# A change to a kernel

A Trainium2 kernel in raw Bass for eight cores. Each change is traced through the code before it is run; then its result is given, and at the end why.

## The inputs

The reference program's inputs, by name, type and shape, before any split over the cores:

~~~text
L0_attn_x: float32 [2, 2048, 256]
L0_attn_wq: float32 [256, 256]
L0_attn_bq: float32 [256]
L0_attn_wu: float32 [256, 256]
L0_attn_bu: float32 [256]
L0_ffn_ln_gamma: float32 [256]
L0_ffn_ln_beta: float32 [256]
L0_ffn_fc1_q: int32 [256, 1024]
L0_ffn_fc1_scales: float32 [2, 1024]
L0_ffn_fc1_bias: float32 [1024]
L0_ffn_fc2_q: int32 [1024, 256]
L0_ffn_fc2_scales: float32 [8, 256]
L0_ffn_fc2_bias: float32 [256]
~~~

## The kernel

This version passes the check below. Parts that the changes do not touch are left out, as marked.

~~~python
from contextlib import ExitStack
import numpy as np
import concourse.bass as bass
import concourse.mybir as mybir
F32 = mybir.dt.float32
F32R = mybir.dt.float32r
I32 = mybir.dt.int32
ALU = mybir.AluOpType
ACT = mybir.ActivationFunctionType
AX = mybir.AxisListType
NCORES = 8
P = 128
EMB = 256
HD = 16
CH = EMB // HD
ROWS = 512
GROUPS = ROWS // P
EH = EMB // P
PLACES = CH // EH
F = 1024
FC = F // P
EPS = 1e-5
SCALE = float(EMB) ** -0.5
BOUND_LIMIT = 60.0
EXACT_INTEGER = 4096.0
LARGEST_EXP = 85.0
RSQRT_GUESS = float(0x5F3759DF + 0x40000000 - 0x00400000)
QT = 512
QS = P * CH // QT
VW = 32
K_ROWS = 4 * HD
COPIES = P // K_ROWS
LATER = GROUPS - 1
WARM = (34, 6, 6, 18)
HIDDEN_STEPS = 6
REST_STEPS = 10
RING = 6
SCORE_SLOTS = 3
CHUNKS = GROUPS * CH
HALVES = 2 * CHUNKS
NEWTON = 3
TURN_X, PROJECT_Q, ROWS_Q, TURN_H, TOP, FC1, FC2 = 0, 2, 4, 6, 8, 9, 9 + EH * FC
SIDE = FC2 + EH * FC
PROJECT_FROM = 4
FIRST_SIDE = 2
FULL_PERIODS = range(1, 14)
def pe_order():
    steps, half, t = [(range(0, SCORE_SLOTS), False, range(0), False)], SCORE_SLOTS, 0
    for period in range(-(-CHUNKS // 3)):
        full = period in FULL_PERIODS
        for halves, before, chunks, behind in ((2, full, 1, True), (3, full, 2, False), (1, False, 0, not full)):
            steps.append((range(half, min(half + halves, HALVES)), before, range(t, min(t + chunks, CHUNKS)), behind))
            half, t = steps[-1][0].stop, steps[-1][2].stop
    return steps
STEPS = pe_order()
def side_order():
    places, unit, projected = {}, 0, 0
    for i, (halves, before, chunks, behind) in enumerate(STEPS):
        for behind_chunks, wanted, weighed in ((False, before, chunks.start), (True, behind, chunks.stop)):
            g, c = divmod(weighed - 1, CH)
            if not wanted or weighed <= FIRST_SIDE or weighed - 1 >= CHUNKS - 1 or (c < 1 and g) or c > CH - 2:
                continue
            if projected < g and c >= PROJECT_FROM:
                places[i, behind_chunks] = ("project", projected), weighed - 1, halves.stop - 1
                projected += 1
            elif unit < SIDE:
                places[i, behind_chunks] = unit, weighed - 1, halves.stop - 1
                unit += 1
    assert unit == SIDE and projected == GROUPS - 1
    return places
SIDE_PLACES = side_order()
SIDE_AT = {unit: weighed for unit, weighed, _ in SIDE_PLACES.values() if unit in range(SIDE)}
SCORED_AT = {unit: half for unit, _, half in SIDE_PLACES.values()}
ORDER_OF_SIDES = [unit for unit, _, _ in SIDE_PLACES.values()]
SIDES_BEFORE_PROJECT = [ORDER_OF_SIDES.index(("project", g)) - g for g in range(GROUPS - 1)]
HEAD_OF_SIDE = [(SIDE_AT[n] - 1) // CH for n in range(SIDE)]
WEIGHED_BEFORE = {n: chunks.start for halves, _, chunks, _ in STEPS for n in halves}
for n in range(RING, HALVES):
    assert (n - RING) // 2 < WEIGHED_BEFORE[n]
def build_program():
    nc = bass.Bass("TRN2", target_bir_lowering=False, num_devices=NCORES)
    def dram(name, shape, dt=F32, kind="ExternalInput"):
        return nc.dram_tensor(name, shape, dt, kind=kind).ap()
    n_columns = 5 * EH + FC + FC * EH + EH * FC
    x_rows = dram("x_rows", [GROUPS, P, EMB])
    x_cols = dram("x_cols", [EH, P, ROWS])
    wq_t = dram("wq_t", [P, EH, EMB])
    wu_t = dram("wu_t", [P, EH, EMB])
    fc1_q = dram("fc1_q", [P, EH * F], I32)
    fc2_q = dram("fc2_q", [P, FC * EMB], I32)
    columns = dram("columns", [P, n_columns])
    bq_row = dram("bq_row", [1, EMB])
    out_cols = dram("out_cols", [EH, P, ROWS], kind="ExternalOutput")
    with ExitStack() as ctx:
        def sb(name, shape, dt=F32):
            return ctx.enter_context(nc.sbuf_tensor(name, shape, dt))
        def sem(name):
            return ctx.enter_context(nc.semaphore(name))
        with ExitStack() as early:
            w1_again = early.enter_context(nc.sbuf_tensor("w1_again", [P, EH * F], I32))
            w2_again = early.enter_context(nc.sbuf_tensor("w2_again", [P, FC * EMB], I32))
            w_lo = early.enter_context(nc.sbuf_tensor("w_lo", [P, FC * EMB], F32R))
            w1_int = early.enter_context(nc.sbuf_tensor("w1_int", [P, EH * F], I32))
            w2_int = early.enter_context(nc.sbuf_tensor("w2_int", [P, FC * EMB], I32))
            key_rows = early.enter_context(nc.sbuf_tensor("key_rows", [P, CH, 2 * COPIES, 2, HD], F32R))
            query_rows = early.enter_context(nc.sbuf_tensor("query_rows", [P, CH, 2, 2, HD], F32R))
            q0_hi = early.enter_context(nc.sbuf_tensor("q0_hi", [P, CH, HD], F32R))
            q0_lo = early.enter_context(nc.sbuf_tensor("q0_lo", [P, CH, HD], F32R))
        ring = sb("ring", [P, RING, 2 * QT])
        y_hi = sb("y_hi", [P, FC, ROWS], F32R)
        y_lo = sb("y_lo", [P, FC, ROWS], F32R)
        keys = sb("keys", [P, GROUPS, CH, P], F32R)
        queries = sb("queries", [P, GROUPS, PLACES, P], F32R)
        values = sb("values", [P, GROUPS, CH, VW])
        x_in = sb("x_in", [P, GROUPS, EMB])
        xT = sb("xT", [P, EH, ROWS])
        xn = sb("xn", [P, GROUPS, EMB])
        hn = sb("hn", [P, GROUPS, EMB])
        xnT = sb("xnT", [P, EH, ROWS])
        hT = sb("hT", [P, EH, ROWS])
        hT_hi = sb("hT_hi", [P, EH, ROWS], F32R)
        hT_lo = sb("hT_lo", [P, EH, ROWS], F32R)
        wq_sb = sb("wq_sb", [P, EH, EMB])
        wu_sb = sb("wu_sb", [P, EH, EMB])
        w1_hi = sb("w1_hi", [P, EH * F], F32R)
        w2_hi = sb("w2_hi", [P, FC * EMB], F32R)
        cols = sb("cols", [P, n_columns])
        bq_sb = sb("bq_sb", [1, EMB])
        q_hi = sb("q_hi", [P, LATER, EH, P], F32R)
        q_lo = sb("q_lo", [P, LATER, EH, P], F32R)
        q_cols = sb("q_cols", [P, LATER, EH, P])
        own_diag = sb("own_diag", [P, LATER, P])
        q_sq = sb("q_sq", [P, GROUPS, EMB])
        y_pre = sb("y_pre", [P, 3, ROWS])
        u = sb("u", [P, EH, ROWS])
        b2_half = sb("b2_half", [P, EH])
        s2_quarter = sb("s2_quarter", [P, EH, FC])
        ident = sb("ident", [P, P])
        ones = sb("ones", [P, P])
        ones_r = sb("ones_r", [2, P], F32R)
        warm_exp = sb("warm_exp", [P, 1])
        stats = sb("stats", [P, GROUPS, 6])
        ln_mv = sb("ln_mv", [P, GROUPS, 2])
        ln_half = sb("ln_half", [P, GROUPS])
        ln_rstd = sb("ln_rstd", [P, GROUPS])
        ln_tmp = sb("ln_tmp", [P, GROUPS])
        length2 = sb("length2", [P, GROUPS, CH])
        own_top = sb("own_top", [P, GROUPS])
        head_top = sb("head_top", [P, GROUPS])
        shift = sb("shift", [P, GROUPS])
        w_top = sb("w_top", [P, 2])
        excess = sb("excess", [P, 3])
        excess_top = sb("excess_top", [P, 1])
        excess_all = sb("excess_all", [1, 1])
        wide = sb("wide", [1, 1], I32)
        rden = sb("rden", [P, QT // VW])
        res = sb("res", [P, 2, EH, P])
        acc_T = sb("acc_T", [P, QT])
        attn = sb("attn", [P, EH, P])
        attn_T = sb("attn_T", [P, EH, P])
        y_tanh = [x_in[:, 2 * b:2 * b + 2, :].rearrange("p g e -> p (g e)") for b in range(2)]
        y = [xn[:, 2 * b:2 * b + 2, :].rearrange("p g e -> p (g e)") for b in range(2)]
        s_cols = hT[:, :, :].rearrange("p h n -> p (h n)").rearrange("p (g h n) -> p g h n", h=EH, n=P)
        half_max = q_hi[:, 0, 0, :].bitcast(F32).rearrange("p (t h) -> p t h", h=2)
        row_max = q_hi[:, 0, 1, 0:CHUNKS].bitcast(F32)
        neg = q_hi[0:CHUNKS, 1, 0, :].bitcast(F32)
        neg_hi = q_lo[0:CHUNKS, 0, 0, :]
        neg_lo = q_lo[0:CHUNKS, 0, 1, :]
        gate = hn[:, :, :].rearrange("p g e -> p (g e)").rearrange("p (h n) -> p h n", h=EH)
        gate_den = q_sq[:, :, :].rearrange("p g e -> p (g e)").rearrange("p (h n) -> p h n", h=EH)
        at = 0
        def column(n):
            nonlocal at
            at += n
            return cols[:, at - n:at]
        bq_c, bu_c, gamma_c, beta_c, b2_c = (column(EH) for _ in range(5))
        b1_c = column(FC)
        s1_c = column(FC * EH).rearrange("p (f k) -> p f k", k=EH)
        s2_c = column(EH * FC)
        scores_ps = ctx.enter_context(nc.psum_tensor("scores", [P, SCORE_SLOTS * 2 * QT], F32))
        accs_ps = ctx.enter_context(nc.psum_tensor("accs", [P, 2 * QT], F32))
        score_ps = [scores_ps[:, i * 2 * QT:(i + 1) * 2 * QT] for i in range(SCORE_SLOTS)]
        acc_ps = [accs_ps[:, 0:QT], accs_ps[:, QT:2 * QT]]
        bank = [scores_ps[:, i * QT:(i + 1) * QT] for i in range(2 * SCORE_SLOTS)]
        x_loaded = [sem(f"x_loaded{g}") for g in range(GROUPS)]
        wq_loaded = sem("wq_loaded")
        cols_loaded = sem("cols_loaded")
        w_loaded = [sem("w1_loaded"), sem("w2_loaded")]
        late_loaded = sem("late_loaded")
        bq_loaded = sem("bq_loaded")
        ident_ready = sem("ident_ready")
        ones_ready = sem("ones_ready")
        ones_r_ready = sem("ones_r_ready")
        value_ones_ready = sem("value_ones_ready")
        ln_step = [sem("ln_first_step"), sem("ln_rest_step"), sem("ln_h_step")]
        xn_ready = [sem("xn_first_ready"), sem("xn_rest_ready")]
        hn_ready = sem("hn_ready")
        x0_turned = sem("x0_turned")
        xnT_ready = [sem("xnT_first_ready"), sem("xnT_rest_ready")]
        q0_in_psum = sem("q0_in_psum")
        q0_hi_ready = sem("q0_hi_ready")
        q0_lo_ready = sem("q0_lo_ready")
        key_hi_spread = sem("key_hi_spread")
        key_lo_spread = sem("key_lo_spread")
        query_hi_spread = sem("query_hi_spread")
        query_lo_spread = sem("query_lo_spread")
        query_bank_turned = sem("query_bank_turned")
        key_bank_turned = sem("key_bank_turned")
        queries0_ready = sem("queries0_ready")
        keys0_ready = sem("keys0_ready")
        q_cols_ready = sem("q_cols_ready")
        q_hi_ready = sem("q_hi_ready")
        q_lo_ready = sem("q_lo_ready")
        stacked = [None] + [sem(f"stacked{g}") for g in range(1, GROUPS)]
        q_sq_ready = sem("q_sq_ready")
        values_ready = sem("values_ready")
        length2_ready = sem("length2_ready")
        own_top_ready = sem("own_top_ready")
        own_diag_ready = sem("own_diag_ready")
        tops_in_psum = sem("tops_in_psum")
        head_top_ready = sem("head_top_ready")
        shift_ready = sem("shift_ready")
        neg_ready = sem("neg_ready")
        neg_whole_ready = sem("neg_whole_ready")
        shift_stacked = sem("shift_stacked")
        hT_hi_ready = sem("hT_hi_ready")
        hT_lo_ready = sem("hT_lo_ready")
        w_hi_ready = sem("w_hi_ready")
        w_lo_ready = sem("w_lo_ready")
        side_in_psum = sem("side_in_psum")
        side_free = sem("side_free")
        y_tanh_ready = sem("y_tanh_ready")
        y_ready = sem("y_ready")
        y_hi_ready = sem("y_hi_ready")
        y_lo_ready = sem("y_lo_ready")
        halves_ready = sem("halves_ready")
        u_seeded = sem("u_seeded")
        clamped_ready = sem("clamped_ready")
        exp_u_ready = sem("exp_u_ready")
        gate_den_ready = sem("gate_den_ready")
        gate_rec_ready = sem("gate_rec_ready")
        gate_ready = sem("gate_ready")
        excess_ready = sem("excess_ready")
        check_in_psum = sem("check_in_psum")
        wide_ready = sem("wide_ready")
        scored = sem("scored")
        exped = sem("exped")
        pv_done = sem("pv_done")
        acc_turned = sem("acc_turned")
        rden_ready = sem("rden_ready")
        attn_ready = sem("attn_ready")
        attn_T_ready = sem("attn_T_ready")
        s_in_psum = sem("s_in_psum")
        s_saved = sem("s_saved")
        gated = sem("gated")
        res_ready = sem("res_ready")
# ... lines 257 to 263 left out
        PARTS = [slice(0, 1), slice(1, GROUPS)]
        def rows_of(g):
            return slice(g * P, (g + 1) * P)
        def rows_of_part(n):
            return slice(PARTS[n].start * P, PARTS[n].stop * P)
        def side_count(again, n):
            return SIDE + n - FC1 + 1 if again else n + 1
        def group_count(again, g):
            return again * GROUPS + g
        def shift_rows(g):
            return (y_hi if g < 2 else y_lo)[0:2, (g % 2) * FC // 2:(g % 2 + 1) * FC // 2, :]\
                .rearrange("r f n -> r (f n)").rearrange("r (c b n) -> r b c n", b=COPIES, n=P)
        STACKS = 2 * COPIES * 4
        def s_place(g, h):
            return acc_ps[g % 2][:, h * P:(h + 1) * P] if g < GROUPS - 1 else bank[h][:, 0:P]
# ... lines 279 to 282 left out
        def _(sp):
# ... lines 284 to 293 left out
            def stack(g, part, key_place, query_place):
                flat = part[:, g - 1, :, :].bitcast(F32)
                for copy in range(COPIES):
                    for place in key_place:
                        start = copy * K_ROWS + place * HD
                        sp.dma_start(keys[start:start + HD, g, :, :].bitcast(F32)
                                     .rearrange("d (c h) n -> d c (h n)", h=EH),
                                     flat.rearrange("p h n -> p (h n)")).then_inc(stacked[g], 16)
                    for place in query_place:
                        start = copy * K_ROWS + place * HD
                        sp.dma_start(queries[start:start + HD, g, :, :].bitcast(F32), flat[:, copy, :])\
                            .then_inc(stacked[g], 16)
# ... lines 306 to 310 left out
            def store(again):
                for g in range(GROUPS):
                    if g < GROUPS - 1:
                        sp.wait_ge(res_ready, again * (GROUPS - 1) + g + 1)
                    else:
                        sp.wait_ge(last_res_ready, EH * (again + 1))
                    sp.dma_start(out_cols[:, :, rows_of(g)].rearrange("h p n -> p h n"), res[:, g % 2, :, :])\
                        .then_inc(stored[g % 2], 16)
            def stack_shift(row, tile):
                for half, shifts in enumerate((y_hi, y_lo)):
                    sp.dma_start(shifts[row:row + 1, :, :].bitcast(F32).rearrange("p f n -> p (f n)"),
                                 tile[half * CHUNKS // 2:(half + 1) * CHUNKS // 2, :].bitcast(F32)).then_inc(shift_stacked, 16)
            store(0)
            sp.wait_ge(wide_ready, 1)
# ... lines 325 to 337 left out
        def _(pool):
# ... lines 339 to 346 left out
            def square(g):
                pool.wait_ge(values_ready, g + 1)
                pool.tensor_tensor(q_sq[:, g, :].rearrange("p (c d) -> p c d", d=HD), values[:, g, :, 0:HD],
                                   values[:, g, :, 0:HD], ALU.mult).then_inc(q_sq_ready, 1)
            def round_weights(n):
                pool.wait_ge(w_loaded[n], 16)
                pool.tensor_scalar((w1_hi, w2_hi)[n][:, :], (w1_int, w2_int)[n][:, :], -128.0, 1.0,
                                   ALU.add, ALU.mult).then_inc(w_hi_ready, 1)
# ... lines 355 to 358 left out
            def split_q(h):
                pool.wait_ge(q_cols_ready, h + 1)
                pool.tensor_scalar(q_hi[:, :, h, :], q_cols[:, :, h, :], 1.0, 0.0, ALU.mult, ALU.add).then_inc(q_hi_ready, 1)
                pool.wait_ge(q_hi_ready, h + 1)
                pool.tensor_tensor(q_lo[:, :, h, :], q_cols[:, :, h, :], q_hi[:, :, h, :].bitcast(F32), ALU.subtract)\
                    .then_inc(q_lo_ready, 1)
# ... lines 365 to 369 left out
            for h in range(EH):
                pool.wait_ge(side_free, side_count(0, TURN_H + h))
                pool.tensor_scalar(hT_hi[:, h, :], hT[:, h, :], 1.0, 0.0, ALU.mult, ALU.add).then_inc(hT_hi_ready, 1)
                pool.wait_ge(hT_hi_ready, h + 1)
# ... lines 374 to 392 left out
            def finish(again):
                for g in range(GROUPS - 1):
                    n = group_count(again, g)
                    pool.wait_ge(s_saved, EH * (n + 1))
                    if again * 2 + g >= 2:
                        pool.wait_ge(stored[g % 2], 16 * (again * 2 + g // 2))
                    pool.tensor_tensor(res[:, g % 2, :, :], s_cols[:, g, :, :], gate[:, :, rows_of(g)], ALU.mult)\
                        .then_inc(gated, 1)
                    pool.wait_ge(gated, again * (GROUPS - 1) + g + 1)
                    pool.tensor_tensor(res[:, g % 2, :, :], res[:, g % 2, :, :], xT[:, :, rows_of(g)], ALU.add)\
                        .then_inc(res_ready, 1)
# ... lines 404 to 414 left out
        def _(act):
# ... lines 416 to 430 left out
            def tanh(again, f):
                n = again * FC + f
                act.wait_ge(side_free, side_count(again, FC1 + EH * f + EH - 1))
                if n >= 2:
                    act.wait_ge(y_ready, n - 1)
                act.activation(y_tanh[f % 2], y_pre[:, f % 3, :], ACT.Tanh, scale=0.5).then_inc(y_tanh_ready, 1)
            def exp_u(again, h):
                act.wait_ge(clamped_ready, again * EH + h + 1)
                act.activation(gate_den[:, h, :], gate_den[:, h, :], ACT.Exp, scale=-1.0).then_inc(exp_u_ready, 1)
            def exponential(again, n):
                g = n // (2 * CH)
                if not again and n % (2 * CH) == 0:
                    act.wait_ge(shift_ready, min(g, 1) + 1)
                act.wait_ge(scored, again * HALVES + n + 1)
                act.activation(ring[:, n % RING, :], score_ps[n % SCORE_SLOTS], ACT.Exp,
                               bias=0.0 if again else shift[:, g:g + 1], scale=SCALE).then_inc(exped, 1)
            for n in range(HALVES):
                exponential(0, n)
                for f in range(FC):
# ... lines 450 to 456 left out
            with act.If(is_wide):
                for f in range(FC):
                    tanh(1, f)
                for h in range(EH):
                    exp_u(1, h)
                for n in range(HALVES):
                    exponential(1, n)
        @block.vector
        def _(dve):
            def layer_norm(src, dst, groups, step, loaded, done):
                count = 0
                def link(ins):
                    nonlocal count
                    count += 1
                    ins.then_inc(step, 1)
# ... lines 472 to 508 left out
            def save_values(g, source):
                return dve.tensor_copy(values[:, g, :, 0:HD].rearrange("p (c h) d -> p h c d", h=EH),
                                       source.rearrange("p (h d c) -> p h c d", h=EH, d=HD))
            def lengths(g):
                dve.wait_ge(q_sq_ready, g + 1)
                dve.tensor_reduce(length2[:, g, :], q_sq[:, g, :].rearrange("p (c d) -> p c d", d=HD), AX.X, ALU.add)\
                    .then_inc(length2_ready, 1)
            def own_tops(first, last):
                dve.wait_ge(length2_ready, last)
                dve.tensor_reduce(own_top[:, first:last], length2[:, first:last, :], AX.X, ALU.max).then_inc(own_top_ready, 1)
                dve.wait_ge(own_top_ready, min(first, 1) + 1)
                for g in range(first, last):
                    dve.tensor_scalar(own_diag[:, max(g - 1, 0), :], ident[:, :], own_top[:, g:g + 1], None, ALU.mult)\
                        .then_inc(own_diag_ready, 1)
            def head_shifts(first, last, source):
                dve.tensor_reduce(head_top[:, first:last], source.rearrange("p (g n) -> p g n", n=P), AX.X, ALU.max)\
                    .then_inc(head_top_ready, 1)
                dve.wait_ge(head_top_ready, min(first, 1) + 1)
                dve.tensor_scalar(shift[:, first:last], head_top[:, first:last], -SCALE, None, ALU.mult)\
                    .then_inc(shift_ready, 1)
# ... lines 529 to 547 left out
            def save_keys0(i):
                dve.wait_ge(key_bank_turned, i + 1)
                dve.tensor_copy(keys[:, 0, i * 4:(i + 1) * 4, :].rearrange("p c n -> p (c n)"), key_bank[i])\
                    .then_inc(keys0_ready, 1)
# ... lines 552 to 565 left out
            def bank_of(again, n):
                return acc_ps[1 if again else (HEAD_OF_SIDE[n] + 1) % 2]
            def turn_h(h):
                n = TURN_H + h
                dve.wait_ge(side_in_psum, n + 1)
                dve.tensor_scalar(hT[:, h, :], bank_of(0, n), gamma_c[:, h:h + 1], beta_c[:, h:h + 1],
                                  ALU.mult, ALU.add).then_inc(side_free, 1)
            def fc1_sum(again, f, k):
                n, m = FC1 + EH * f + k, again * FC + f
                dve.wait_ge(side_in_psum, side_count(again, n))
                pre = y_pre[:, f % 3, :]
                if k == 0:
                    if m >= 3:
                        dve.wait_ge(y_ready, m - 2)
                    dve.tensor_scalar(pre, bank_of(again, n), s1_c[:, f, 0:1], b1_c[:, f:f + 1], ALU.mult, ALU.add)\
                        .then_inc(side_free, 1)
                else:
                    dve.wait_ge(side_free, side_count(again, n - 1))
                    dve.scalar_tensor_tensor(out=pre, in0=bank_of(again, n), scalar=s1_c[:, f, 1:2], in1=pre,
                                             op0=ALU.mult, op1=ALU.add).then_inc(side_free, 1)
            def hidden(again, f):
                m = again * FC + f
                dve.wait_ge(y_tanh_ready, m + 1)
                if m >= 2:
                    dve.wait_ge(y_lo_ready, m - 1)
                dve.scalar_tensor_tensor(out=y[f % 2], in0=y_tanh[f % 2], scalar=1.0, in1=y_pre[:, f % 3, :],
                                         op0=ALU.add, op1=ALU.mult).then_inc(y_ready, 1)
            def seed_u(again):
                dve.wait_ge(halves_ready, 2)
                dve.wait_ge(xnT_ready[0], 1)
                dve.wait_ge(xnT_ready[1], EH)
                for h in range(EH):
                    dve.tensor_scalar(u[:, h, :], xnT[:, h, :], b2_half[:, h:h + 1], None, ALU.add).then_inc(u_seeded, 1)
            def add_z(again, h, f):
                n = FC2 + FC * h + f
                dve.wait_ge(side_in_psum, side_count(again, n))
                if f == 0:
                    dve.wait_ge(u_seeded, EH * (again + 1))
                else:
                    dve.wait_ge(side_free, side_count(again, n - 1))
                dve.scalar_tensor_tensor(out=u[:, h, :], in0=bank_of(again, n), scalar=s2_quarter[:, h, f:f + 1],
                                         in1=u[:, h, :], op0=ALU.mult, op1=ALU.add).then_inc(side_free, 1)
            def clamp_u(again, h):
                dve.wait_ge(side_free, side_count(again, FC2 + FC * (h + 1) - 1))
                dve.tensor_scalar(gate_den[:, h, :], u[:, h, :], LARGEST_EXP, -LARGEST_EXP, ALU.min, ALU.max)\
                    .then_inc(clamped_ready, 1)
            def gate_reciprocal(again, h, g):
                dve.wait_ge(gate_den_ready, again * EH + h + 1)
                dve.reciprocal(gate[:, h, rows_of(g)], gate_den[:, h, rows_of(g)]).then_inc(gate_rec_ready, 1)
# ... lines 615 to 642 left out
            def save_s(again, g):
# ... lines 644 to 651 left out
                for h in range(EH):
                    dve.wait_ge(s_in_psum, EH * n + h + 1)
                    s_part, bias = s_place(g, h), bu_c[:, h:h + 1]
                    if g < GROUPS - 1:
                        dve.tensor_scalar(s_cols[:, g, h, :], s_part, bias, None, ALU.add).then_inc(s_saved, 1)
                    else:
                        dve.scalar_tensor_tensor(out=s_cols[:, g, h, :], in0=s_part, scalar=bias, in1=gate[:, h, rows_of(g)],
                                                 op0=ALU.add, op1=ALU.mult).then_inc(s_saved, 1)
                if g == GROUPS - 1:
                    for h in range(EH):
                        dve.wait_ge(s_saved, EH * n + h + 1)
                        dve.tensor_tensor(res[:, g % 2, h, :], s_cols[:, g, h, :], xT[:, h, rows_of(g)], ALU.add)\
                            .then_inc(last_res_ready, 1)
            def excesses(part):
                if part < 2:
                    dve.wait_ge(w_hi_ready, part + 1)
                    dve.tensor_reduce(w_top[:, part:part + 1], (w1_hi, w2_hi)[part][:, :].bitcast(F32), AX.X, ALU.max,
                                      apply_absolute_value=True).then_inc(excess_ready, 1)
                    return
                dve.wait_ge(length2_ready, GROUPS)
# ... lines 672 to 678 left out
            def side(n):
                if n < PROJECT_Q:
# ... lines 681 to 683 left out
                    dve.wait_ge(xnT_ready[1], h + 1)
                    dve.sem_inc(side_free, 1)
                elif n < ROWS_Q:
                    h = n - PROJECT_Q
# ... lines 688 to 690 left out
                    dve.wait_ge(q_cols_ready, h + 1)
                    dve.sem_inc(side_free, 1)
                elif n < TURN_H:
                    groups = (1, 2) if n == ROWS_Q else (3,)
# ... lines 695 to 697 left out
                    dve.wait_ge(values_ready, groups[-1] + 1)
                    dve.sem_inc(side_free, 1)
                elif n < TOP:
                    turn_h(n - TURN_H)
# ... lines 702 to 705 left out
                elif n == TOP:
                    dve.wait_ge(side_in_psum, n + 1)
                    head_shifts(1, GROUPS, bank_of(0, n)[:, 0:LATER * P])
                    dve.wait_ge(shift_ready, 2)
                    dve.sem_inc(side_free, 1)
                elif n < FC2:
                    fc1_sum(0, *divmod(n - FC1, EH))
# ... lines 713 to 724 left out
                if n >= FC2 and (n - FC2 + 1) % FC == 0:
                    clamp_u(0, (n - FC2) // FC)
            def side_at(i, behind):
                if (i, behind) in SIDE_PLACES:
                    what = SIDE_PLACES[i, behind][0]
                    if what in range(SIDE):
                        side(what)
                    else:
                        save_s(0, what[1])
            for i, (_, _, chunks, _) in enumerate(STEPS):
                side_at(i, False)
                for t in chunks:
                    g, c = divmod(t, CH)
                    if c == CH - 1 and g < GROUPS - 1:
# ... lines 739 to 743 left out
                    for q in range(GROUPS):
                        if t == SIDE_AT[FC2 + FC] + 2 + q:
                            gate_reciprocal(0, 0, q)
                        if t == SIDE_AT[SIDE - 1] + 2:
                            gate_reciprocal(0, 1, q)
                side_at(i, True)
            normalise(0, GROUPS - 1)
            dve.wait_ge(check_in_psum, 1)
# ... lines 752 to 757 left out
            with dve.If(is_wide):
                def rest_of_weights(n):
                    dve.wait_ge(w_loaded[n], 32)
                    dve.scalar_tensor_tensor(out=w_lo[:, :], in0=(w1_again, w2_again)[n][:, :], scalar=-128.0,
                                             in1=(w1_hi, w2_hi)[n][:, :].bitcast(F32), op0=ALU.add, op1=ALU.subtract)\
                        .then_inc(w_lo_ready, 1)
# ... lines 764 to 774 left out
                for h in range(EH):
                    for g in range(GROUPS):
                        gate_reciprocal(1, h, g)
                for t in range(CHUNKS):
                    for h in range(2):
                        dve.wait_ge(rowmax_scored, 2 * t + h + 1)
                        dve.tensor_reduce(half_max[:, t, h:h + 1], score_ps[h][:, :], AX.X, ALU.max)\
                            .then_inc(rowmax_reduced, 1)
                dve.wait_ge(rowmax_reduced, 2 * CHUNKS)
                dve.tensor_reduce(row_max[:, :], half_max[:, :, :], AX.X, ALU.max).then_inc(row_max_ready, 1)
                dve.wait_ge(row_max_turned, 1)
                dve.tensor_scalar(neg_hi[:, :], score_ps[2][0:CHUNKS, 0:P], -1.0, None, ALU.mult).then_inc(neg_ready, 1)
                dve.tensor_scalar(neg[:, :], score_ps[2][0:CHUNKS, 0:P], -1.0, None, ALU.mult).then_inc(row_max_turned, 1)
                dve.wait_ge(row_max_turned, 2)
                dve.wait_ge(neg_ready, 1)
# ... lines 790 to 794 left out
        def _(pe):
            def turn_q(g, place):
                for h in range(EH):
                    mm = pe.transpose(place[:, h * P:(h + 1) * P], q_cols[:, g - 1, h, :], ident[:, :])
                return mm
            def keep_warm(place, times):
                for _ in range(times):
                    pe.transpose(place[:, 0:P], ident[:, :], ident[:, :])
            def turn_queries0(i):
                for c in range(4 * i, 4 * i + 4):
                    mm = pe.transpose(query_bank[i][:, (c % 4) * P:(c % 4 + 1) * P], query_rows[:, 2 * c:2 * c + 2, :, :, :]
                                      .bitcast(F32).rearrange("p c l r d -> p (c l r d)"), ident[:, :])
                mm.then_inc(query_bank_turned, 1)
            def turn_keys0(i):
                for t in range(4 * i, 4 * i + 4):
                    mm = pe.transpose(key_bank[i][:, (t % 4) * P:(t % 4 + 1) * P], key_rows[:, t, :, :, :].bitcast(F32)
                                      .rearrange("p r l d -> p (r l d)"), ident[:, :])
                mm.then_inc(key_bank_turned, 1)
            def head_tops(first, last, place):
                mm = pe.matmul(place, ones[:, :], own_diag[:, 0:last - first, :].rearrange("p g n -> p (g n)"),
                               start=True, stop=True)
                return mm
            pe.wait_ge(ident_ready, 2)
            keep_warm(accs_ps, WARM[0])
            pe.wait_ge(xn_ready[0], 1)
            for h in range(EH):
                mm = pe.transpose(x0_ps[:, h * P:(h + 1) * P], xn[:, 0, h * P:(h + 1) * P], ident[:, :])
            mm.then_inc(x0_turned, 1)
            pe.wait_ge(ones_ready, 1)
            pe.wait_ge(bq_loaded, 16)
            pe.matmul(q0_ps, ones[0:1, :], bq_sb[:, :], start=True, stop=False)
            keep_warm(accs_ps, WARM[1])
            pe.wait_ge(wq_loaded, 16)
            pe.wait_ge(xnT_ready[0], 1)
            for k in range(EH):
                mm = pe.matmul(q0_ps, xnT[:, k, rows_of(0)], wq_sb[:, k, :], start=False, stop=(k == EH - 1))
            mm.then_inc(q0_in_psum, 1)
            keep_warm(accs_ps, WARM[2])
            pe.wait_ge(key_hi_spread, 1)
            pe.wait_ge(key_lo_spread, 1)
            turn_keys0(0)
            pe.wait_ge(query_hi_spread, 1)
            pe.wait_ge(query_lo_spread, 1)
            turn_queries0(0)
            turn_queries0(1)
            pe.wait_ge(own_diag_ready, 1)
            head_tops(0, 1, top0_ps).then_inc(tops_in_psum, 1)
            turn_keys0(1)
            def side(again, n):
                place = acc_ps[1 if again else (HEAD_OF_SIDE[n] + 1) % 2]
                done = side_count(again, n)
                if not again and HEAD_OF_SIDE[n]:
                    g = HEAD_OF_SIDE[n]
                    if HEAD_OF_SIDE[n - 1] < g:
                        pe.wait_ge(acc_turned, EH * g)
                    if n == SIDES_BEFORE_PROJECT[g - 1]:
                        pe.wait_ge(s_saved, EH * g)
                def side_is_free():
                    if n:
                        pe.wait_ge(side_free, done - 1)
                if again:
                    w1, w2 = [w_lo, w_lo, w1_hi, w1_hi], [w_lo, w_lo, w2_hi, w2_hi]
                    parts = [1, 0, 1, 0]
                else:
                    w1, w2, parts = [w1_hi] * 2, [w2_hi] * 2, [1, 0]
                if n < PROJECT_Q:
                    h = n - TURN_X
                    if n == 0:
                        pe.wait_ge(keys0_ready, 4)
                    pe.wait_ge(xn_ready[1], LATER)
                    side_is_free()
                    for i in range(LATER):
                        mm = pe.transpose(place[:, i * P:(i + 1) * P], xn[:, 1 + i, h * P:(h + 1) * P], ident[:, :])
                elif n < ROWS_Q:
                    h = n - PROJECT_Q
                    pe.wait_ge(xnT_ready[1], EH)
                    side_is_free()
                    for k in range(EH):
                        mm = pe.matmul(place[:, 0:LATER * P], wq_sb[:, k, h * P:(h + 1) * P], xnT[:, k, rows_of_part(1)],
                                       start=(k == 0), stop=(k == EH - 1))
                elif n < TURN_H:
                    pe.wait_ge(q_cols_ready, EH)
                    side_is_free()
                    for i, g in enumerate((1, 2) if n == ROWS_Q else (3,)):
                        mm = turn_q(g, place[:, i * EMB:(i + 1) * EMB])
                elif n < TOP:
                    h = n - TURN_H
                    pe.wait_ge(hn_ready, GROUPS)
                    side_is_free()
                    for g in range(GROUPS):
                        mm = pe.transpose(place[:, g * P:(g + 1) * P], hn[:, g, h * P:(h + 1) * P], ident[:, :])
                elif n == TOP:
                    pe.wait_ge(own_diag_ready, GROUPS)
                    side_is_free()
                    mm = head_tops(1, GROUPS, place[:, 0:LATER * P])
                elif n < FC2:
                    f, k = divmod(n - FC1, EH)
                    if n == FC1:
                        pe.wait_ge(hT_hi_ready, EH)
                        pe.wait_ge(hT_lo_ready, EH)
                        pe.wait_ge(w_hi_ready, 1)
                    side_is_free()
                    for i, (w, lo) in enumerate(zip(w1, parts)):
                        mm = pe.matmul(place, w[:, k * F + f * P:k * F + (f + 1) * P], (hT_hi, hT_lo)[lo][:, k, :],
                                       start=(i == 0), stop=(i == len(parts) - 1))
                else:
                    h, f = divmod(n - FC2, FC)
                    if n == FC2:
                        pe.wait_ge(w_hi_ready, 2)
                    pe.wait_ge(y_hi_ready, again * FC + f + 1)
                    pe.wait_ge(y_lo_ready, again * FC + f + 1)
                    side_is_free()
                    for i, (w, lo) in enumerate(zip(w2, parts)):
                        mm = pe.matmul(place, w[:, f * EMB + h * P:f * EMB + (h + 1) * P], (y_hi, y_lo)[lo][:, f, :],
                                       start=(i == 0), stop=(i == len(parts) - 1))
                mm.then_inc(side_in_psum, 1)
            def score(target, t, h, shifted):
                g, c = divmod(t, CH)
                for b in range(COPIES):
                    half = slice(b * K_ROWS, (b + 1) * K_ROWS)
                    mm = pe.matmul(target[:, b * QT:(b + 1) * QT], keys[half, g, c, :],
                                   queries[half, g, 4 * h:4 * h + 4, :].rearrange("p c n -> p (c n)"),
                                   start=True, stop=not shifted)
                if shifted:
                    for b in range(COPIES):
                        mm = pe.matmul(target[:, b * QT:(b + 1) * QT], ones_r[:, :], shift_rows(g)[:, b, 4 * h:4 * h + 4, :],
                                       start=False, stop=True)
                return mm
            def score_half(again, n):
                t, h = divmod(n, 2)
                g, c = divmod(t, CH)
                if not again and g == 0:
                    if c % 4 == 0 and h == 0:
                        pe.wait_ge(keys0_ready, c // 4 + 1)
                    if t == 0:
                        pe.wait_ge(queries0_ready, h + 1)
                    if n == 1:
                        pe.wait_ge(head_top_ready, 1)
                elif not again and c == 0 and h == 0:
                    pe.wait_ge(stacked[g], 16 * STACKS)
                if n >= SCORE_SLOTS:
                    pe.wait_ge(exped, again * HALVES + n - SCORE_SLOTS + 1)
                score(score_ps[n % SCORE_SLOTS], t, h, again).then_inc(scored, 1)
            def weigh(again, t):
                g, c = divmod(t, CH)
                if c == 0:
                    if not again:
                        pe.wait_ge(values_ready, g + 1)
                        if g == 0:
                            pe.wait_ge(value_ones_ready, 1)
                            pe.wait_ge(keys0_ready, CH // 4)
                        pe.wait_ge(side_free, len([n for n in SIDE_AT if SIDE_AT[n] <= t]))
                    n = group_count(again, g)
                    if n >= 2:
                        pe.wait_ge(s_saved, EH * (n - 1))
                pe.wait_ge(exped, again * HALVES + 2 * t + 2)
                for q in range(QS):
                    mm = pe.matmul(acc_ps[g % 2][q * VW:(q + 1) * VW, :], values[:, g, c, :],
                                   ring[:, (2 * t + q // 2) % RING, q % 2 * QT:(q % 2 + 1) * QT], start=(c == 0), stop=(c == CH - 1),
                                   skip_group_check=True)
                if c == CH - 1:
                    mm.then_inc(pv_done, 1)
            def project(again, g):
                pe.wait_ge(late_loaded, 32)
                n = group_count(again, g)
                if g < GROUPS - 1:
                    if not again:
                        pe.wait_ge(side_free, SIDES_BEFORE_PROJECT[g])
                    pe.wait_ge(attn_T_ready, EH * (n + 1))
                    for h in range(EH):
                        for k in range(EH):
                            mm = pe.matmul(s_place(g, h), wu_sb[:, k, h * P:(h + 1) * P], attn_T[:, k, :],
                                           start=(k == 0), stop=(k == EH - 1))
                    mm.then_inc(s_in_psum, EH)
                else:
                    for k in range(EH):
                        pe.wait_ge(attn_T_ready, EH * n + k + 1)
                        for h in range(EH):
                            mm = pe.matmul(s_place(g, h), wu_sb[:, k, h * P:(h + 1) * P], attn_T[:, k, :],
                                           start=(k == 0), stop=(k == EH - 1))
                            if k == EH - 1:
                                mm.then_inc(s_in_psum, 1)
            def side_at(again, i, behind):
                if (i, behind) in SIDE_PLACES:
                    what = SIDE_PLACES[i, behind][0]
                    if what not in range(SIDE):
                        project(again, what[1])
                    elif not again:
                        side(again, what)
            def attention(again):
                for i, (halves, _, chunks, _) in enumerate(STEPS):
                    for n in halves:
                        score_half(again, n)
                        if n == 1 and not again:
                            turn_keys0(2)
                            pe.wait_ge(keys0_ready, 2)
                            turn_keys0(3)
                    side_at(again, i, False)
                    for t in chunks:
                        weigh(again, t)
                    side_at(again, i, True)
                if not again:
                    pe.wait_ge(excess_ready, 6)
                    pe.transpose(acc_ps[0][0:1, 0:P], excess_top[:, :], ident[:, :]).then_inc(check_in_psum, 1)
                keep_warm(score_ps[2], WARM[3])
                project(again, GROUPS - 1)
            attention(0)
            pe.wait_ge(wide_ready, 1)
            is_wide = pe.value_load(wide[0:1, 0:1])
            with pe.If(is_wide):
                pe.wait_ge(s_saved, EH * GROUPS)
                pe.wait_ge(w_lo_ready, 1)
                for n in range(FC1, FC2):
                    side(1, n)
                pe.wait_ge(w_lo_ready, 2)
                for n in range(FC2, SIDE):
                    side(1, n)
                for t in range(CHUNKS):
                    for h in range(2):
                        if t:
                            pe.wait_ge(rowmax_reduced, 2 * t + h - 1)
                        score(score_ps[h], t, h, False).then_inc(rowmax_scored, 1)
                pe.wait_ge(row_max_ready, 1)
                pe.transpose(score_ps[2][0:CHUNKS, 0:P], row_max[:, :], ident[:, :]).then_inc(row_max_turned, 1)
                pe.wait_ge(ones_r_ready, 1)
                pe.wait_ge(shift_stacked, 16 * 4)
                pe.wait_ge(side_free, side_count(1, SIDE - 1))
                attention(1)
    return nc
def kernel(L0_attn_x, L0_attn_wq, L0_attn_bq, L0_attn_wu, L0_attn_bu, L0_ffn_ln_gamma, L0_ffn_ln_beta,
           L0_ffn_fc1_q, L0_ffn_fc1_scales, L0_ffn_fc1_bias, L0_ffn_fc2_q, L0_ffn_fc2_scales, L0_ffn_fc2_bias):
    from concourse.bass_utils import run_bass_kernel_spmd
    def halves(a):
        return np.asarray(a).reshape(-1, P).T
    def by_place(a):
        a = np.asarray(a)
        return a.reshape(a.shape[:-1] + (EH, PLACES, HD)).swapaxes(-1, -2).reshape(a.shape)
    shape = L0_attn_x.shape
    x = np.asarray(L0_attn_x).reshape(NCORES, ROWS, EMB)
    wq_t = by_place(np.asarray(L0_attn_wq).T).reshape(EH, P, EMB).transpose(1, 0, 2)
    wu_t = np.asarray(L0_attn_wu).T.reshape(EH, 2, EH, 2, HD, EMB).transpose(1, 0, 3, 4, 2, 5).reshape(P, EH, EMB)
    fc1_q = np.asarray(L0_ffn_fc1_q).reshape(EH, P, F).transpose(1, 0, 2).reshape(P, EH * F)
    fc2_q = np.asarray(L0_ffn_fc2_q).reshape(FC, P, EMB).transpose(1, 0, 2).reshape(P, FC * EMB)
    s1 = np.asarray(L0_ffn_fc1_scales).reshape(EH, FC, P).transpose(2, 1, 0).reshape(P, FC * EH)
    s2 = np.asarray(L0_ffn_fc2_scales).reshape(FC, EH, P).transpose(2, 1, 0).reshape(P, EH * FC)
    columns = np.concatenate([halves(by_place(L0_attn_bq)), halves(L0_attn_bu), halves(L0_ffn_ln_gamma),
                              halves(L0_ffn_ln_beta), halves(L0_ffn_fc2_bias), halves(L0_ffn_fc1_bias), s1, s2], axis=1)
    shared = {"wq_t": wq_t, "wu_t": wu_t, "fc1_q": fc1_q, "fc2_q": fc2_q, "columns": columns,
              "bq_row": by_place(L0_attn_bq).reshape(1, EMB)}
    shared = {name: np.ascontiguousarray(a) for name, a in shared.items()}
    in_maps = []
    for core in range(NCORES):
        in_maps.append({"x_rows": np.ascontiguousarray(x[core].reshape(GROUPS, P, EMB)),
                        "x_cols": np.ascontiguousarray(x[core].T.reshape(EH, P, ROWS)), **shared})
    nc = build_program()
    done = run_bass_kernel_spmd(nc, in_maps, core_ids=list(range(NCORES)))
    rows = [done.results[core]["out_cols"].reshape(EMB, ROWS).T for core in range(NCORES)]
    return np.ascontiguousarray(np.concatenate(rows, axis=0).reshape(shape))
~~~

## The check

Each version is built for the chip and then run in the instruction-level simulator with its race detector on. The run must end, and the outputs must be finite and agree with the reference within bounds. A version can fail by a data race, a semaphore race, a deadlock, NaN or inf, wrong values, a read of memory that it has not written, or a refusal by the build. The simulator fills memory that was never written with NaN and refuses most reads of bytes that still belong to an earlier tile.

## Change 1, to the kernel above

~~~diff
--- before.py
+++ after.py
@@ -43,14 +43,10 @@
 SIDE = FC2 + EH * FC
 PROJECT_FROM = 4
 FIRST_SIDE = 2
-FULL_PERIODS = range(1, 14)
 def pe_order():
-    steps, half, t = [(range(0, SCORE_SLOTS), False, range(0), False)], SCORE_SLOTS, 0
-    for period in range(-(-CHUNKS // 3)):
-        full = period in FULL_PERIODS
-        for halves, before, chunks, behind in ((2, full, 1, True), (3, full, 2, False), (1, False, 0, not full)):
-            steps.append((range(half, min(half + halves, HALVES)), before, range(t, min(t + chunks, CHUNKS)), behind))
-            half, t = steps[-1][0].stop, steps[-1][2].stop
+    steps = [(range(0, 2), False, range(0), False)]
+    for t in range(CHUNKS):
+        steps.append((range(min(2 * t + 2, HALVES), min(2 * t + 4, HALVES)), True, range(t, t + 1), False))
     return steps
 STEPS = pe_order()
 def side_order():
@@ -994,6 +990,8 @@
                         weigh(again, t)
                     side_at(again, i, True)
                 if not again:
+                    pe.wait_ge(side_free, SIDE)
+                    pe.wait_ge(s_saved, EH * (GROUPS - 1))
                     pe.wait_ge(excess_ready, 6)
                     pe.transpose(acc_ps[0][0:1, 0:P], excess_top[:, :], ident[:, :]).then_inc(check_in_psum, 1)
                 keep_warm(score_ps[2], WARM[3])
~~~

### Trace

1. Hunks.
 - Hunk 1 removes `FULL_PERIODS` and rewrites `pe_order`. It alters `STEPS` and all that derives from it: `SIDE_PLACES`, `SIDE_AT`, `SCORED_AT`, `ORDER_OF_SIDES`, `SIDES_BEFORE_PROJECT`, `HEAD_OF_SIDE`, `WEIGHED_BEFORE`. It touches the order of scores (score slots), weighs (acc banks, `ring`) and sides.
 - Hunk 2 adds two PE waits, `side_free` ≥ 41 and `s_saved` ≥ 6, before the check transpose into `acc_ps[0]`.

2. Constants: CHUNKS 64, HALVES 128, FC1 9, FC2 25, SIDE 41. Step 0 has halves 0,1. The step for chunk t has halves 2t+2, 2t+3, then a side, then weigh t. t=0 gives 2,3; t=31 gives 64,65; t=62 gives 126,127; t=63 gives none. Every half and chunk occurs once.

3. `side_order`: a place at t needs t>2, t-1<63, c≤14 and c≥1 unless g=0, with g,c = divmod(t-1,16). Group 0 has t=3..15: units 0..12. Group 1 has c=1,2,3: 13,14,15; c=4: project 0; c=5..14: 16..25. Group 2: 26,27,28, project 1, 29..38. Group 3: 39,40, then project 2 at t=53. unit=41 and projected=3, so the assert holds. `behind` is always False, so the DVE and PE calls with True find nothing.

4. Ring: the assert asks (n-6)//2 < `WEIGHED_BEFORE[n]`; n=2t+2 gives t-2 < t. Exp n waits `scored` n+1, and that score follows weigh t-1 on PE. The Trainium skill states that matmuls complete in program order, so the slot's last reader has finished.

5. Score slots: half 3 waits `exped` ≥ 1, half 64 waits ≥ 62. Weigh t waits `exped` ≥ 2t+2, and both halves were scored one step earlier. No cycle there. Half 2 still comes after `turn_keys0(3)`, as before; only its step changed. Weigh 0 still waits `keys0_ready` 4 before it writes an acc bank.

6. Could group 1 be scored before its operands can exist? Half 32 sits in step t=15 and waits `stacked[1]`, fed from units 2,3 (t=5,6). Exp 32 waits `shift_ready` 2, from TOP, unit 8 at t=11. Weigh 16 waits `values_ready` 2, from unit 4 at t=7. All precede on PE and DVE.

7. Acc banks: `HEAD_OF_SIDE` is (16g+c-1)//16 = g for c≥1, so units 0..12 use bank 1, 13..25 bank 0, 26..38 bank 1, 39,40 bank 0, opposite to the group being weighed. Weigh 16 waits `side_free` 13, weigh 32 waits 26, weigh 48 waits 39: exactly the units in the bank to be reused. Units 13, 26, 39 wait `acc_turned` 2, 4, 6.

8. Projects: `SIDES_BEFORE_PROJECT` = 16-0, 30-1, 43-2 = 16, 29, 41. Project g waits those counts, and units 16 and 29 wait `s_saved` 2 and 4. No unit 41 exists, so nothing among the sides orders PE behind `save_s(0, 2)` in bank 0. Does the check transpose overwrite it? The added `s_saved` ≥ 6 closes that, and `side_free` ≥ 41 covers units 39,40.

9. Can the added waits hang? Each DVE side shown adds one to `side_free`; PE's own `done - 1` counting needs the same total of 41. `save_s` for three groups adds six; the last is at DVE step t=53, before `normalise(0, GROUPS - 1)`. Neither needs PE work behind the waits. Later increments come only in the wide pass.

10. `keep_warm(score_ps[2])` and `project(0, 3)` into banks 0,1 follow weigh 63, which waited `exped` 128. Those slots are idle.

11. DVE gate work: `SIDE_AT[33]`=41, so reciprocals fall at t=43..46; unit 32's clamp was at t=41. `SIDE_AT[40]`=50 gives t=52, after the clamp at t=51. The ACT placement of `tanh` and `exp_u` is left out. While DVE waits at t=43, PE can still score through step 45, half 93, against `SCORED_AT[33]`=87. Old spacing over one, two and three units was at least 0, 2 and 5 halves; now 2, 4 and 6. The least spacing is not reduced.

12. The hidden-layer placement inside `side`, and `excesses`, are partly left out. Printed unit order is unchanged, and y for f=7 (units 23,24) still precedes unit 32. `SCORED_AT` tops at 105, leaving room below 128.

13. Aliases: `s_cols` over `hT` is first written after project 0; PE took `hT_lo_ready` before unit 9. `attn_T` is rewritten at chunk 31, after `save_s(0, 0)` saw project 0 finish.

14. Wide pass: projects use the same places, weigh 32 waits `s_saved` 10, and bank 1 was freed by the wait on the last wide side. The DVE loop there is partly left out.

15. No fault follows from the printed lines. The riskiest access is the check transpose into `acc_ps[0]` after project 2, closed by `pe.wait_ge(s_saved, EH * (GROUPS - 1))`. What remains is a possible stall through unseen ACT or DVE placement. The forecast is a pass.

Verdict before the run: it passes the check (chance of passing: 83 in 100).

### Result

The version passed the check. It also gave the right result on a Trainium2 chip.

## Why change 1 passed

A near version failed with a data race:

~~~text
PsumBankConflict: PSUM bank conflict (core 0): PE WRITE(accs) and the earlier DVE READ(accs) both use PSUM bank 6, partitions 0-31, and nothing orders them: the earlier instruction is DVE instruction #187 and engine PE is only synchronized with DVE instructions through #181.
Prior Instruction I-1301 : DVE TensorScalarPtr out=[dt.float32@hT_set+640:[[1024, 128], [1, 128]]] in=[dt.float32@accs_set+128:[[1024, 128], [1, 128]], dt.float32@cols_set+3:[[50, 128], [1, 1]]] op0=AluOpType.add reverse0=False op1=AluOpType.bypass reverse1=False apply_transpose=False is_tensor_scalar_addr=False is_scalar_tensor_tensor=False is_tensor_tensor_scan=False negate_second_output=False  update:S[s_saved]++1
[cut]
~~~

From that version to this one:

~~~diff
--- before.py
+++ after.py
@@ -991,4 +991,6 @@
                     side_at(again, i, True)
                 if not again:
+                    pe.wait_ge(side_free, SIDE)
+                    pe.wait_ge(s_saved, EH * (GROUPS - 1))
                     pe.wait_ge(excess_ready, 6)
                     pe.transpose(acc_ps[0][0:1, 0:P], excess_top[:, :], ident[:, :]).then_inc(check_in_psum, 1)
~~~

The weak place is `acc_ps[0]` after group 2. `s_place(2, h)` lies in that bank. The check transpose writes `acc_ps[0][0:1, 0:P]`, so PE must first know that DVE's reads in `save_s(0, 2)` are over.

The passing kernel got this from a side. Counted from its `pe_order`, project 2 falls before unit 40, so `if n == SIDES_BEFORE_PROJECT[g - 1]` made unit 40 wait for `s_saved` 6. The new order puts all 41 units first, and that wait belongs to no unit.

The near version shows the gap. The read DVE instruction has output offset 640 = 2·256 + 128, accs offset 128 and column 3: group 2, h = 1, incrementing `s_saved`. PE knew DVE only through #181, and the read is #187. The write is not named, but after project 2 the check transpose is the only printed PE write to that bank in the first pass.

`pe.wait_ge(s_saved, EH * (GROUPS - 1))` closes it. The other added wait repeats project 2's count of 41. The rule comes from the message and the Trainium skill's PSUM page: two engines on one bank and quadrant need ordering, even at other addresses.

The trace in hindsight. The forecast was right; step 8 decided it, naming the lost wait and the line that replaces it.

Step 9, "PE's own `done - 1` counting needs the same total of 41": this is loose rather than false. In the first pass unit 40 asks 40 and `project(0, 2)` asks 41; the first wide side, with `done` 42, does ask 41. Step 9, "Later increments come only in the wide pass": `s_saved` goes on to 8 with group 3, which PE awaits as `EH * GROUPS` before any wide side. Step 12, "`SCORED_AT` tops at 105": that is unit 40; project 2's entry, at t=53, is 109.

Steps 11 to 14 rested partly on left-out ACT and DVE lines. The pass settles the doubt about a stall for the pass that ran; whether the wide pass ran is not shown.

To carry over. When a schedule is regenerated, list the waits attached to a particular unit number and check that the unit still exists after the event it guards; if not, find which later write to that PSUM bank needs the wait.
